# A change to a kernel

A Trainium2 kernel in raw Bass. Each change is traced through the code before it is run; then its result is given, and at the end why.

## The inputs

From the reference program:

~~~python
kernel_name = 'mk_decoder_postln_d1_seqx_r4_3a8886'
~~~

The reference program's inputs, by name, type and shape:

~~~text
x: float32 [8, 256, 512]
ctx_2048: float32 [8, 256, 512]
mask_Bx1xSxS_fk0: float32 [8, 1, 256, 256]
L0_attn_w_qkv: float32 [4096, 512]
L0_attn_w_gate: float32 [2048, 512]
L0_attn_w_beta: float32 [16, 512]
L0_attn_w_alpha: float32 [16, 512]
L0_attn_log_A: float32 [16]
L0_attn_dt_bias: float32 [16]
L0_attn_conv_w: float32 [4096, 1, 4]
L0_attn_rms_w: float32 [128]
L0_attn_w_out: float32 [512, 2048]
L0_xattn_Wq: float32 [512, 512]
L0_xattn_Wk: float32 [512, 512]
L0_xattn_Wv: float32 [512, 512]
L0_xattn_Wo: float32 [512, 512]
L0_xattn_gate: float32 [1, 32, 1, 1]
L0_ffn_w_router: float32 [512]
L0_ffn_wq: float32 [512, 2048]
L0_ffn_bq: float32 [2048]
L0_ffn_wk: float32 [512, 1024]
L0_ffn_bk: float32 [1024]
L0_ffn_wv: float32 [512, 1024]
L0_ffn_bv: float32 [1024]
L0_ffn_wo: float32 [2048, 512]
L0_ffn_w_gate: float32 [512, 2048]
L0_ffn_w_up: float32 [512, 2048]
L0_ffn_w_down: float32 [2048, 512]
L0_ffn_ln1_w: float32 [512]
L0_ffn_ln2_w: float32 [512]
~~~

## The kernel

This version passes the check below. Parts that the changes do not touch are left out, as marked.

~~~python
import itertools
from contextlib import ExitStack
import numpy as np
import concourse.bass as bass
from concourse import mybir
F32 = mybir.dt.float32
ALU = mybir.AluOpType
ACT = mybir.ActivationFunctionType
AX_X = mybir.AxisListType.X
P = 128
B, S, D = 8, 256, 512
TOK = B * S
NT = TOK // P
KC = D // P
GH, VH = 8, 2
NH = GH * VH
NC = S // P
UNITS = GH * B
# ... lines 19 to 21 left out
def wait(engine, sem, value):
    if not isinstance(value, int) or value > 0:
        engine.wait_ge(sem, value)
class Space:
    def __init__(self, nc, stack, prefix, sem_stack=None):
        self.nc, self.stack, self.prefix, self.sems = nc, stack, prefix, []
        self.sem_stack = sem_stack or stack
    def sb(self, name, shape, dtype=F32):
        return self.stack.enter_context(self.nc.sbuf_tensor(self.prefix + name, shape, dtype))
    def bank(self, name):
        return self.stack.enter_context(self.nc.psum_tensor(self.prefix + name, [P, 512], F32))
    def sem(self, name):
        made = self.sem_stack.enter_context(self.nc.semaphore(self.prefix + name))
        self.sems.append(made)
        return made
PAIRS_B = B // 2
DOUBLES = GH * PAIRS_B
# ... lines 39 to 49 stand in the diff
        packed = a.sb("packed", [P, LOW + 2, TR])
        scan_in = a.sb("scan_in", [P, VH * SPAN])
        beta_cols = a.sb("beta_cols", [P, NT * NH])
        w_ba = a.sb("w_ba", [P, KC, 2 * NH])
        log_a, dt_bias, neg_a = a.sb("log_a", [P, NH]), a.sb("dt_bias", [P, NH]), a.sb("neg_a", [P, NH])
# ... lines 55 to 67 stand in the diff
        kq_p = a.sb("kq_p", [P, 2, 2, VH, 2, P])
        first = a.sb("first", [P, 2 * VH * NC, TR])
# ... lines 70 to 92 left out
        stats, moments = a.sb("stats", [P, 4, 6]), a.sb("moments", [P, PAIRS_B, 4, 2])
        ln_den, ln_eps = a.sb("ln_den", [P, PAIRS_B, 4]), a.sb("ln_eps", [P, 1])
# ... lines 95 to 99 left out
        bank_p = [a.bank(f"p{n}") for n in range(2)]
# ... lines 101 to 104 left out
        sem = a.sem
# ... lines 106 to 113 left out
        ln_measured, ln_averaged, ln_rooted, ln_inverted, ln_made_rows = (sem(n) for n in (
# ... lines 115 to 118 left out
        qk_ready, squared, summed, v_ready, gate_ready = (sem(n) for n in (
# ... lines 120 to 123 left out
        kq_done, turned, tok_copied = sem("kq_done"), sem("turned"), sem("tok_copied")
# ... lines 125 to 132 left out
        w0_done, u0_made, across_done, ks_done, r1_made, w1_done, u1_made = (sem(n) for n in (
            "w0_done", "u0_made", "across_done", "ks_done", "r1_made", "w1_done", "u1_made"))
# ... lines 135 to 140 stand in the diff
            return of_chunk.rearrange("p i h (g j) -> p i h g j", j=VH)[:, :, :, :, j]
        def unit_cols(tile, c, j):
# ... lines 143 to 149 left out
        def pe_slot(pe, w, project, solve, post):
            par, oth, nxt = w % 2, (w + 1) % 2, w + 1
            batch, group = nxt % PAIRS_B, nxt // PAIRS_B
            def proj(m, k0, k1):
                bank = bank_p[m % 2]
                if k0 == 0:
                    pe.wait_ge(w_loaded[m], 16 * (group + 1))
                    if m < 2:
                        wait(pe, gate_ready, 2 * nxt - 1 + m)
# ... lines 159 to 165 left out
            def sums():
# ... lines 167 to 171 left out
                for n, i in enumerate(BLOCK):
                    pe.matmul(bank_m[1][i, 0:S], ones[:, :], qk_sq[:, n // 2, n % 2, :], start=True, stop=True).then_inc(summed, 1)
# ... lines 174 to 188 left out
            def turn_tokens():
# ... lines 190 to 197 left out
                mm.then_inc(turned, 1)
# ... lines 199 to 320 left out
            def turn_logits():
                pe.wait_ge(logits_copied, 1)
                for q in range(4):
                    mm = pe.transpose(bank_g[:, q * P:(q + 1) * P], logits[:, q * P:(q + 1) * P], ident)
                mm.then_inc(logits_turned, 1)
            def turn_alpha():
                pe.wait_ge(alpha_made, 1)
# ... lines 328 to 333 stand in the diff
                proj(1, 0, KC)
# ... lines 335 to 337 left out
                for k in range(KC):
                    for n, i in enumerate(BLOCK):
                        mm = pe.matmul(bank_f[i, :], w_ba[:, k, :], x_t[:, k, n * WINDOW:(n + 1) * WINDOW], start=(k == 0),
# ... lines 341 to 353 left out
            if solve:
                products()
                across()
# ... lines 357 to 362 stand in the diff
            if solve:
# ... lines 364 to 379 stand in the diff
                g_step(2)
            if post:
# ... lines 382 to 401 stand in the diff
                f32_step()
# ... lines 403 to 421 left out
        def act_slot(act, w, project, solve, post):
# ... lines 423 to 428 left out
            def silu_qk(m):
                wait(act, conv_step, 12 * nxt + 3 * (m + 1))
                wait(act, kq_p_made, w)
                act.activation(qk[:, oth, m], acc[:, m], ACT.Silu).then_inc(qk_ready, 1)
            def silu_v(j):
                wait(act, conv_step, 12 * nxt + 3 * (j + 3))
                wait(act, turned, w + 1)
                act.activation(v_t[:, j], acc[:, j], ACT.Silu).then_inc(v_ready, 1)
            def silu_gate(j):
# ... lines 438 to 440 left out
                act.activation(gate[:, oth, :, j, :], bank_p[j][:].rearrange("p (e n) -> p e n", e=2), ACT.Silu)\
                    .then_inc(gate_ready, 1)
# ... lines 443 to 448 stand in the diff
                silu_qk(0)
                silu_qk(1)
                act.wait_ge(qk_ready, 2)
                act.activation(qk_sq[:].rearrange("p m e n -> p (m e n)"), qk[:, oth].rearrange("p m e n -> p (m e n)"),
# ... lines 453 to 458 left out
                act.activation(small, u, ACT.Ln, bias=1.0).then_inc(ln_made, 1)
# ... lines 460 to 467 left out
                act.activation(k_norm[:], k_den[:], ACT.Sqrt).then_inc(k_rooted, 1)
# ... lines 469 to 474 left out
            if solve:
                wait(act, turned, w + 1)
                wait(act, k_rooted, w + 1)
                for e in range(2):
                    for c in range(NC):
                        op = act.activation(v_tok[:, par, e, :, c, :],
                                            bank_n[e][:].rearrange("p (j c n) -> p j c n", j=VH, c=NC)[:, :, c, :], ACT.Copy,
                                            scale=k_norm[:, e, c:c + 1])
                op.then_inc(tok_copied, 1)
            if post:
                wait(act, w0_done, w)
                wait(act, gam_made, w)
                for e in range(2):
                    for j in range(VH):
                        at = bank_g[:, (e * VH + j) * P:(e * VH + j + 1) * P]
# ... lines 490 to 495 stand in the diff
                tap(1)
                silu_qk(0)
            if post:
                wait(act, w1_done, w)
                for e in range(2):
                    for j in range(VH):
# ... lines 502 to 507 stand in the diff
                wait(act, summed, 4 * nxt)
                act.activation(qk_sq[:].rearrange("p m e n -> p (m e n)"), qk[:, oth].rearrange("p m e n -> p (m e n)"),
                               ACT.Square).then_inc(squared, 1)
            if post:
                wait(act, o_squared, w - 1)
                for e in range(2):
                    wait(act, o_done, 2 * (w - 1) + e + 1)
                    for j in range(VH):
                        for c in range(NC):
                            n = j * NC + c
# ... lines 518 to 523 stand in the diff
                act.activation(k_norm[:], k_den[:], ACT.Sqrt).then_inc(k_rooted, 1)
            if post:
                wait(act, den_made, w)
                act.activation(rms_den[:], rms_den[:], ACT.Sqrt).then_inc(rooted, 1)
            if w - 2 >= DOUBLES - PAIRS_B:
                measure(w - 2 - DOUBLES + PAIRS_B)
# ... lines 530 to 542 left out
            if solve:
                wait(act, g64_done, w + 1)
                act.activation(y_full[0:2 * TR, par, :, 2 * TR:P], bank_g[0:2 * TR, :].rearrange("p (n m) -> p n m", n=EA),
                               ACT.Copy, scale=-1.0).then_inc(y64_made, 1)
        def dve_slot(v, w, project, solve, post):
            par, oth, nxt = w % 2, (w + 1) % 2, w + 1
            group = nxt // PAIRS_B
            def conv(m, first=1, end=TAPS):
                wait(v, tapped, 4 * nxt + m + 1)
                to = acc[:, m % 2]
                bank = bank_p[m % 2][:].rearrange("p (e n) -> p e n", e=2)
                for d in range(first, end):
                    if d > 1:
                        wait(v, conv_step, 12 * nxt + 3 * m + d - 1)
                    v.scalar_tensor_tensor(out=to[:, :, d:S], in0=bank[:, :, 0:S - d], scalar=taps[:, group, m, TAPS - 1 - d:TAPS - d],
                                           in1=to[:, :, d:S], op0=ALU.mult, op1=ALU.add).then_inc(conv_step, 1)
            def scan(e):
                wait(v, alpha_loaded, 48 * (nxt + 1))
                wait(v, kq_p_made, w + 1)
                v.tensor_tensor_scan(decay[:, e], alpha[:, e], scan_in[:, :], 0.0, ALU.mult, ALU.add).then_inc(decay_made, 1)
            def copy_sums():
                wait(v, summed, 4 * (nxt + 1))
# ... lines 565 to 584 left out
            def mask(s):
# ... lines 586 to 598 left out
            def decays_from_logits():
# ... lines 600 to 609 left out
                for j in range(VH):
                    bias = dt_bias[:].rearrange("p (g j) -> p g j", j=VH)[:, None, None, :, j].to_broadcast([P, 4, 2, GH])
# ... lines 612 to 636 left out
            def average(n):
# ... lines 638 to 641 left out
                for t in range(4):
                    v.bn_aggr(moments[:, n, t, :], stats[:, t, :]).then_inc(ln_averaged, 1)
            def normalise(n):
                wait(v, ln_rooted, n + 1)
                v.reciprocal(ln_den[:, n, :], ln_den[:, n, :]).then_inc(ln_inverted, 1)
                wait(v, ln_inverted, n + 1)
# ... lines 648 to 653 stand in the diff
                decays_from_logits()
                copy_sums()
# ... lines 656 to 695 left out
            if solve:
                mask(2)
# ... lines 698 to 700 left out
                join(2)
            if project:
# ... lines 703 to 708 stand in the diff
                copy_sums()
            if solve:
# ... lines 711 to 714 left out
            if solve:
                mask(4)
# ... lines 717 to 741 left out
            if post:
                wait(v, gate_ready, 2 * w)
                for e in range(2):
                    wait(v, o_turned, 2 * (w - 1) + e + 1)
# ... lines 746 to 751 stand in the diff
                wait(v, f64_done, w + 1)
                v.tensor_copy(f_64[2 * TR:P].rearrange("p n m -> p (n m)"), bank_f[2 * TR:P, :]).then_inc(f64_taken, 1)
# ... lines 754 to 758 left out
            if w == DOUBLES:
                v.wait_ge(y_added, 4 * DOUBLES)
# ... lines 761 to 790 left out
        with nc.Block() as block:
            @block.sync
            def _(sp):
                for n in range(4):
                    at = slice(n * WINDOW, (n + 1) * WINDOW)
                    sp.dma_start(x_t[:, :, at], sources["x_t"][:, :, at]).then_inc(x_loaded[n], 16)
                    if n == 0:
                        for m in range(2):
                            sp.dma_start(w_g[:, :, m, :], w_in[0][:, :, m * P:(m + 1) * P]).then_inc(w_loaded[m], 16)
                        sp.dma_start(taps[:], conv_w.rearrange("g p m n -> p g m n")).then_inc(taps_loaded, 16)
                        sp.dma_start(w_ba[:], sources["w_ba"]).then_inc(ba_loaded, 16)
                        sp.dma_start(ident, sources["ident"]).then_inc(ident_loaded, 16)
                for to, source in ((log_a, "log_a"), (dt_bias, "dt_bias")):
                    sp.dma_start(to[:], sources[source]).then_inc(gates_loaded, 16)
                for m in range(2, 6):
                    sp.dma_start(w_g[:, :, m, :], w_in[0][:, :, m * P:(m + 1) * P]).then_inc(w_loaded[m], 16)
                for to, source in ((rms, "rms_w"), (packed, "packed"), (scan_in, "scan_in")):
                    sp.dma_start(to[:], sources[source]).then_inc(consts, 16)
                sp.wait_ge(rows_made, 1)
                sp.dma_start(alpha_dram.rearrange("(a p) m -> p a m", a=2), alpha_rows).then_inc(stored, 16)
                sp.wait_ge(stored, 16)
                sp.wait_ge(zeroed, 1)
                def rows(w):
                    wait(sp, decay_made, 2 * w)
                    source = alpha_dram[8 * w:8 * w + 8, :].rearrange("(x c) m -> c x m", c=NC)
                    to = alpha[:].rearrange("p e (j n) -> p (e j) n", j=VH)
                    for at, c, skip in ((1, 0, 1), (P + 1, 1, 1), (S + 1, 1, 0)):
                        sp.dma_start(to[:, :, at:at + P - skip], source[c][:, skip:P].partition_broadcast(P)).then_inc(alpha_loaded, 16)
                for w in range(DOUBLES):
                    rows(w)
                    if w == 0:
                        sp.dma_start(tokens[:], sources["x_tok"]).then_inc(tokens_loaded, 16)
                        for to, source in ahead[0]:
                            sp.dma_start(to, source).then_inc(ahead[2], 16)
                    if w and w % PAIRS_B == 0:
                        for m in range(6):
                            wait(sp, projected, 6 * (w - 1) + m + 1)
                            sp.dma_start(w_g[:, :, m, :], w_in[w // PAIRS_B][:, :, m * P:(m + 1) * P]).then_inc(w_loaded[m], 16)
# ... lines 829 to 837 stand in the diff
                slots(pe, pe_slot)
# ... lines 839 to 843 left out
            def _(v):
                v.memset(ln_eps[:], LN_EPS)
                v.memset(ones[:], 1.0).then_inc(set_up, 1)
# ... lines 847 to 852 stand in the diff
                g.memset(x_half[:], 0.0)
# ... lines 854 to 858 left out
ROWS = B * SEL
# ... lines 860 to 866 left out
XT = D // P
PAIRS = XH // 2
QT = S // P
# ... lines 870 to 876 stand in the diff
    with ExitStack() as stack:
# ... lines 878 to 890 stand in the diff
        probs_t = a.sb("probs_t", [P, 2, 4, 2, KT, P])
# ... lines 892 to 895 left out
        attn_t = a.sb("attn_t", [P, 2, XT, P])
        w_router = a.sb("w_router", [P, D])
        before = a.sb("before", [P, NC, S])
        all_ones = a.sb("all_ones", [P, P])
        stats, moments = a.sb("stats", [P, NT, 6]), a.sb("moments", [P, B, NC, 2])
        ln_den, ln_eps = a.sb("ln_den", [P, B, NC]), a.sb("ln_eps", [P, 1])
# ... lines 902 to 911 left out
        bank_o, bank_p = a.bank("o"), a.bank("p")
        sem = a.sem
        ones_set, gains_made = sem("ones_set"), sem("gains_made")
        ctx_loaded, mask_loaded, mask_guarded = sem("ctx_loaded"), sem("mask_loaded"), sem("mask_guarded")
# ... lines 916 to 919 left out
        turned = [sem(f"turned{j}") for j in range(2)]
# ... lines 921 to 925 left out
        pair_measured, pair_averaged, pair_rooted, pair_inverted, pair_made = (sem(n) for n in (
            "pair_measured", "pair_averaged", "pair_rooted", "pair_inverted", "pair_made"))
# ... lines 928 to 934 stand in the diff
        BEHIND = ("ak0", "ak1", "ak1", "q0", "q1", "v0", "out1", "out1", "v1", "k0", "k1", "av0", "av0", "av1", "out0", "out0")
# ... lines 936 to 970 left out
        ring = [*bank_s, bank_t[0], bank_t[1], bank_o, bank_p]
        for n, use in enumerate(order):
            dve = use[0] in BY_DVE
            count[dve] += 1
            at = n % 8 if n < len(PROJECT) else 7
# ... lines 976 to 982 stand in the diff
            q, t = divmod(g % (QT * XT), XT)
            return g // (QT * XT) % 2, q, t, v % 2
        def pe_make(pe, use, first=True, last=True):
            what, at = use
            bank = bank_of[use]
            halves_now = [h for h in range(2) if (first, last)[h]]
            quarters_now = [k for k in range(KC) if (first, last)[k // 2]]
            if first:
# ... lines 991 to 1004 left out
            if what in ("x0", "x1"):
                for k in range(KC):
                    mm = pe.transpose(bank[:, k * P:(k + 1) * P], tokens[:, NC * at + int(what[-1]), k * P:(k + 1) * P], ident)
            elif what in ("q0", "q1"):
                wait_taken(pe, ("x1", at))
                mm = project(w_q, int(what[-1]), x_b)
            elif what in ("k0", "k1"):
# ... lines 1012 to 1024 stand in the diff
                mm = pe.matmul(bank[:, 0:S], all_ones[:, :], diag[:].rearrange("p c n -> p (c n)"), start=True, stop=True)
            elif what == "count":
                wait(pe, chosen_made, at + 1)
                pe.matmul(bank[:, 0:NC], counts[:, SEL:SEL + P], chosen[:, at, :], start=True, stop=False)
                mm = pe.matmul(bank[:, 0:NC], all_ones[:, :], chosen_before[:, at, :], start=False, stop=True)
            else:
                wait(pe, normed, XT * (at + 1))
# ... lines 1032 to 1035 left out
        def pe_all(pe):
            def score(v):
                if v % HALVES == 0:
                    wait(pe, rotated, 2 * (v // HALVES + 1))
                    wait(pe, keyed, 2 * (v // HALVES + 1))
                    wait_taken(pe, ("ak1", v // HALVES))
# ... lines 1042 to 1047 left out
            def turn_probs(v):
                for i in range(4):
# ... lines 1050 to 1057 left out
                    mm.then_inc(turned[i % 2], 1)
            def weigh(v):
# ... lines 1060 to 1064 left out
                if v % HALVES == 0:
                    wait_taken(pe, ("av1", v // HALVES))
# ... lines 1067 to 1076 left out
            wait_taken(pe, ("av1", 0))
            wait_taken(pe, ("k1", 0))
# ... lines 1079 to 1088 left out
        def act_take(act, use):
# ... lines 1090 to 1092 left out
            bank = bank_of[use]
# ... lines 1094 to 1110 left out
        def root(act, b):
            wait(act, averaged, QT * (b + 1))
            act.activation(ln_den[:, b, :], moments[:, b, :, 1], ACT.Sqrt, bias=ln_eps[:, 0:1]).then_inc(ln_rooted, 1)
        def act_all(act):
            def exps(v):
                for i in range(4):
                    wait(act, topped, 4 * v + i + 1)
                    for kind in range(2):
                        at = probs[:, v % 3, i, kind, :]
                        op = act.activation(at, at, ACT.Exp, bias=low[:, v % 3, i, kind:kind + 1], scale=-1.0)
                    op.then_inc(exped, 1)
            def copy(v, m):
                wait(act, turned[0], 2 * v + m + 1)
# ... lines 1124 to 1134 stand in the diff
                copy(u, 0)
                if ended(u, 0):
# ... lines 1137 to 1148 left out
        def dve_take(v, use):
# ... lines 1150 to 1152 left out
            bank = bank_of[use]
            if what in ("q0", "q1", "k0", "k1"):
# ... lines 1155 to 1160 left out
                v.transpose(raw[:, 2 * m:2 * m + 2, :].rearrange("p t n -> p (t n)"), bank[:, :]).then_inc(taken_dve, 1)
            elif what == "count":
                wait(v, made, made_at[use])
                v.tensor_copy(seat[:, at, :], bank[:, 0:NC]).then_inc(taken_dve, 1)
# ... lines 1165 to 1169 left out
            else:
# ... lines 1171 to 1173 left out
                v.tensor_tensor(tokens[:, at, :], tokens[:, at, :], bank[:, :], ALU.add).then_inc(taken_dve, 1)
                wait_taken(v, use)
                v.bn_stats(stats[:, at, :], tokens[:, at, :]).then_inc(added, 1)
                wait(v, added, at + 1)
                v.bn_aggr(moments[:, at // QT, at % QT, :], stats[:, at, :]).then_inc(averaged, 1)
        def turn_back(v, what, b):
            m = int(what[-1])
            wait(v, spun, 4 * b + (0 if what[0] == "q" else 2) + m + 1)
            if what[0] == "q":
                v.transpose(by_sin[:, m].rearrange("p t n -> p (t n)"), raw[:, 2 * m:2 * m + 2, :].rearrange("p t n -> p (t n)"))\
                    .then_inc(unspun, 1)
                return
            for t in (2 * m, 2 * m + 1):
                op = v.transpose(keys[:, b % 2, t, 0, :], raw[:, t, :])
            op.then_inc(keyed, 1)
# ... lines 1189 to 1213 left out
        def normalise_pair(v):
# ... lines 1215 to 1219 left out
            for t in tiles:
                v.bn_aggr(moments[:, t // NC, t % NC, :], stats[:, t, :]).then_inc(pair_averaged, 1)
            wait(v, pair_rooted, 1)
            v.reciprocal(ln_den[:, B - 2:B, :], ln_den[:, B - 2:B, :]).then_inc(pair_inverted, 1)
# ... lines 1224 to 1228 left out
        def rate(v, b):
            wait(v, ln_rooted, b + 1)
            v.reciprocal(ln_den[:, b, :], ln_den[:, b, :]).then_inc(ln_inverted, 1)
            wait(v, ln_inverted, b + 1)
            for c in range(NC):
                at = tokens[:, NC * b + c, :]
                v.tensor_scalar(at, at, moments[:, b, c, 0:1], ln_den[:, b, c:c + 1], ALU.subtract, ALU.mult).then_inc(row_normed, 1)
# ... lines 1236 to 1263 left out
        def dve_all(dve):
            def tops(v, *pairs):
                if v % HALVES == 0 and pairs[0] == 0:
                    wait(dve, mask_guarded, v // HALVES + 1)
                wait(dve, turned[0], 2 * (v - 2))
                wait(dve, turned[1], 2 * (v - 2))
                par, q, t, h = place(v)
                for i in pairs:
                    wait(dve, scored, 4 * v + i + 1)
                    for kind in range(2):
                        op = dve.tensor_tensor_reduce(out=probs[:, v % 3, i, kind, :], in0=bank_s[i][:, kind * S:(kind + 1) * S],
                                                      in1=mask[:, par, q, :] if kind == 0 else zeros[:, :], scale=-1.0,
                                                      scalar=-LOWEST_F32, op0=ALU.add, op1=ALU.min,
                                                      accum_out=low[:, v % 3, i, kind:kind + 1])
                    op.then_inc(topped, 1)
            def copy(v, m):
# ... lines 1280 to 1290 stand in the diff
                    choose(dve, u // HALVES - 2)
# ... lines 1292 to 1314 left out
            for use in TAIL:
                dve_take(dve, use)
                if use[0] == "out":
                    rate(dve, B - 1)
                if use[0] == "spread":
                    choose(dve, B - 1)
            wait(dve, picked, B)
        with nc.Block() as block:
            @block.sync
            def _(sp):
# ... lines 1325 to 1331 stand in the diff
                for b in range(B):
                    load(b)
                    if b == 0:
                        for to, source in ((w_router[:], choice_sources[0]), (before[:], choice_sources[1]), (counts[:], choice_sources[2])):
                            sp.dma_start(to, source).then_inc(choice_loaded, 16)
                        for old in used:
# ... lines 1338 to 1348 stand in the diff
            def _(v):
                v.memset(zeros[:], 0.0).then_inc(zeros_set, 1)
                v.memset(ln_eps[:], LN_EPS)
                v.memset(all_ones[:], 1.0)
# ... lines 1353 to 1359 stand in the diff
                dve_all(v)
                v.wait_ge(taken_dve, count[True])
# ... lines 1362 to 1368 stand in the diff
                for b in range(B):
                    g.wait_ge(mask_loaded, 16 * (b + 1))
                    at = mask[:, b % 2]
                    g.tensor_scalar(at, at, LOWEST_F32, None, ALU.max).then_inc(mask_guarded, 1)
                    for what in ("q0", "q1", "spread", "k0", "k1"):
# ... lines 1374 to 1399 left out
def ffn_phase(nc, used, tokens, chosen_rows, tables_dram, causal_dram, ln_dram, bias_dram, w_qkv_dram, w_o_dram, w_gu_dram, w_down_dram,
              ident, out):
    pick, labels, counts = chosen_rows
    with ExitStack() as stack:
# ... lines 1404 to 1414 left out
        sem = a.sem
        small_loaded, bias_loaded = sem("small_loaded"), sem("bias_loaded")
        qkv_loaded = [sem(f"qkv_loaded{m}") for m in range(8)]
        bias = tall[:, 0:8, :].rearrange("p m n -> p (m n)")
        f = Space(nc, stack, "fb_")
        update = f.sb("update", [P, RT, D])
# ... lines 1421 to 1428 left out
        raw, rotated = work[:, 0:2], work[:, 2:4]
# ... lines 1430 to 1446 left out
        bank = [f.bank(f"b{n}") for n in range(8)]
# ... lines 1448 to 1453 left out
        sem = f.sem
# ... lines 1455 to 1458 left out
        projected, biased, multiplied, rotary_done, turned, copied = (sem(n) for n in (
# ... lines 1460 to 1475 left out
        with nc.Block() as block:
            @block.sync
            def _(sp):
                for to, source in ((table, tables_dram), (ln, ln_dram), (causal, causal_dram)):
                    sp.dma_start(to[:], source).then_inc(small_loaded, 16)
                for m in range(8):
                    sp.dma_start(wide[:, :, m * D:(m + 1) * D], w_qkv_dram[:, :, m * D:(m + 1) * D]).then_inc(qkv_loaded[m], 16)
                    if m == 0:
                        sp.dma_start(bias, bias_dram.partition_broadcast(P)).then_inc(bias_loaded, 16)
# ... lines 1485 to 1491 left out
                for t in range(NT):
                    sp.wait_ge(base_made, t + 1)
                    sp.dma_start(out[t], tokens[:, t, :]).then_inc(base_stored, 16)
                sp.wait_ge(base_stored, 16 * NT)
            @block.tensor
            def _(pe):
                def turn_rows(n, r):
                    pe.wait_ge(scaled, RT * n + r + 1)
                    to = bank_h if n == 0 else bank_n
# ... lines 1501 to 1605 left out
            def _(act):
# ... lines 1607 to 1620 left out
                for n, (m, r) in enumerate(STEPS[:TURNED]):
                    act.wait_ge(turned, n + 1)
                    to = q_t[:, 4 * m:4 * m + 4] if m < 4 else k_t[:, 4 * (m - 4):4 * (m - 3)]
# ... lines 1624 to 1658 left out
            def _(v):
                def normalise(n, r, source, weight):
# ... lines 1661 to 1665 left out
                    to = bank_h if n == 0 else bank_n
# ... lines 1667 to 1682 left out
                for n, (m, r) in enumerate(STEPS):
                    v.wait_ge(projected, n + 1)
                    if n < TURNED:
                        to = raw[:, n % 2, :]
                        wait(v, multiplied, 3 * (n - 1))
                    else:
                        to = val[:, r, (m - 6) * D:(m - 5) * D]
# ... lines 1690 to 1817 left out
    return dict(ident=eye, packed=np.ascontiguousarray(packed), scan_in=np.ascontiguousarray(np.concatenate([one, one], 1)))
def host_cross(i):
    f = lambda a: np.ascontiguousarray(a)
    w = lambda n: f(i[n].reshape(4, 128, 512).transpose(1, 0, 2))
    return dict(
        xw_q=w("L0_xattn_Wq"), xw_k=w("L0_xattn_Wk"), xw_v=w("L0_xattn_Wv"), xw_o=w("L0_xattn_Wo"),
        ctx_t=f(i["ctx_2048"].reshape(2048, 512).T.reshape(4, 128, 2048).transpose(1, 0, 2)),
        mask=f(i["mask_Bx1xSxS_fk0"].reshape(8, 2, 128, 256).transpose(0, 2, 1, 3)),
# ... lines 1826 to 1850 left out
    before = np.stack([(pos[None, :] < (p + 128 * c)[:, None]) for c in range(2)], 1).astype(np.float32)
# ... lines 1852 to 1857 left out
    return dict(before=before, counts=np.ascontiguousarray(counts), f_table=np.ascontiguousarray(table),
                causal=np.ascontiguousarray(causal.reshape(2, 128, 256).transpose(1, 0, 2)))
def build_program(nc, d, alpha_dram, out):
    with ExitStack() as stack:
        a = Space(nc, stack, "")
        tokens = a.sb("tokens", [P, NT, D])
        ident = a.sb("ident", [P, P])
        pick = a.sb("pick", [P, NC, B, SEL])
        labels = a.sb("labels", [P, B, NC, 2])
        counts = a.sb("counts", [P, SEL + P + NC + RT])
        chosen_rows = (pick, labels, counts)
        with ExitStack() as turned:
            t = Space(nc, turned, "", stack)
            x_t = t.sb("x_t", [P, KC, TOK])
            cos, sin = t.sb("cos", [P, S]), t.sb("sin", [P, S])
            halves = t.sb("halves", [P, 2])
# ... lines 1874 to 1884 stand in the diff
def kernel(**inputs):
# ... lines 1886 to 1893 left out
    alpha_dram = nc.dram_tensor("alpha_rows", (UNITS * VH * NC, P), F32).ap()
# ... lines 1895 to 1898 left out
~~~

## The check

Each version is built for the chip and then run in the instruction-level simulator with its race detector on. The run must end, and the outputs must be finite and agree with the reference within bounds. A version can fail by a data race, a semaphore race, a deadlock, NaN or inf, wrong values, a read of memory that it has not written, or a refusal by the build. The simulator fills memory that was never written with NaN and refuses most reads of bytes that still belong to an earlier tile.

## Change 1, to the kernel above

~~~diff
--- before.py
+++ after.py
@@ -39,11 +39,16 @@
 LOW = 4
 TR = 32
 SPAN = 2 * P + P + 1
-def delta_phase(nc, sem_stack, tokens, x_t, ident, sources, alpha_dram, ahead):
+def delta_phase(nc, sem_stack, tokens, x_t, ident, sources, alpha_dram, ahead, room, first_batch):
     w_in, conv_w, w_out = sources["w_in"], sources["conv_w"], sources["w_out"]
     with ExitStack() as stack:
         a = Space(nc, stack, "dr_", sem_stack)
-        w_g = a.sb("w_g", [P, KC, 6, P])
+        x_b, ctx_b, raw, keys, cross_weights, weights_loaded, first_ctx = first_batch
+        w_g = room[0][:, 0:KC * 6 * P].rearrange("p (k m n) -> p k m n", k=KC, m=6)
+        acc = room[0][:, KC * 6 * P:KC * 6 * P + 4 * S].rearrange("p (a b n) -> p a b n", a=2, b=2)
+        qk_sq = room[1][:, 0:4 * S].rearrange("p (a b n) -> p a b n", a=2, b=2)
+        v_t = room[1][:, 4 * S:8 * S].rearrange("p (a b n) -> p a b n", a=VH, b=2)
+        alpha = room[2][:, :].rearrange("p (a n) -> p a n", a=2)
         taps = a.sb("taps", [P, GH, 4, TAPS])
         wo_g = a.sb("wo_g", [P, VH, D])
         rms = a.sb("rms", [P, 1])
@@ -55,13 +60,9 @@
         ones = a.sb("ones", [P, TR])
         sum_rows = a.sb("sum_rows", [P, S])
         eps = a.sb("eps", [P, 1])
-        alpha = a.sb("alpha", [P, 2, VH * SPAN])
         decay = a.sb("decay", [P, 2, VH * SPAN])
         dec_gam = a.sb("dec_gam", [P, 2, VH, NC, P])
-        acc = a.sb("acc", [P, 2, 2, S])
         qk = a.sb("qk", [P, 2, 2, 2, S])
-        qk_sq = a.sb("qk_sq", [P, 2, 2, S])
-        v_t = a.sb("v_t", [P, VH, 2, S])
         gate = a.sb("gate", [P, 2, 2, VH, S])
         n_mat = a.sb("n_mat", [P, 2 * VH * NC, P])
         qk_dec = a.sb("qk_dec", [P, 2, 2, VH, NC, P])
@@ -135,6 +136,10 @@
         o_done, o_squared, den_made, rooted, inverted, o_normed = (sem(n) for n in (
             "o_done", "o_squared", "den_made", "rooted", "inverted", "o_normed"))
         o_turned, gated_made, y_done, y_added = sem("o_turned"), sem("gated_made"), sem("y_done"), sem("y_added")
+        early_made, early_act, early_dve, ctx_ready = (sem(n) for n in ("early_made", "early_act", "early_dve", "ctx_ready"))
+        EARLY = ("x0", "x1", "ak0", "ak1", "q0", "q1")
+        def early_bank(what):
+            return bank_p[EARLY.index(what) % 2]
         WINDOW = 4 * P
         def logit_of(first, c, j):
             of_chunk = bank_g[:, :].rearrange("p (h c i n) -> p i h c n", h=2, c=NC, i=4)[:, :, :, c, first:first + NH]
@@ -328,6 +333,31 @@
                 for n in range(2):
                     mm = pe.transpose(bank_f[:, n * P:(n + 1) * P], alpha_cols[:, n * P:(n + 1) * P], ident)
                 mm.then_inc(alpha_turned, 1)
+            def ahead_of_cross(what, first=True, last=True):
+                n = EARLY.index(what)
+                bank = early_bank(what)
+                if n == 0:
+                    pe.wait_ge(gate_ready, 2 * DOUBLES)
+                    pe.wait_ge(ln_made_rows, 4)
+                elif first and n > 1:
+                    pe.wait_ge(early_act, n - 1)
+                if what in ("x0", "x1"):
+                    for k in range(KC):
+                        mm = pe.transpose(bank[:, k * P:(k + 1) * P], tokens[:, n, k * P:(k + 1) * P], ident)
+                else:
+                    if what == "ak0" and first:
+                        pe.wait_ge(weights_loaded[1], 16)
+                        pe.wait_ge(ctx_ready, 16)
+                    if what == "q0" and first:
+                        pe.wait_ge(weights_loaded[0], 16)
+                    weight, source = (cross_weights[1], ctx_b) if what[0] == "a" else (cross_weights[0], x_b)
+                    for h in [h for h in range(2) if (first, last)[h]]:
+                        m = 2 * (n % 2) + h
+                        for k in range(KC):
+                            mm = pe.matmul(bank[:, h * S:(h + 1) * S], weight[:, k, m * P:(m + 1) * P], source[:, k, :],
+                                           start=(k == 0), stop=(k == KC - 1))
+                if last:
+                    mm.then_inc(early_made, 1)
             if w < 0:
                 pe.wait_ge(x_loaded[0], 16)
                 proj(0, 0, KC)
@@ -357,6 +387,10 @@
                 turn_tokens()
             if post:
                 post_w0()
+            if w == DOUBLES - 1:
+                ahead_of_cross("x0")
+            if w == DOUBLES:
+                ahead_of_cross("q1", True, False)
             if project:
                 proj(0, 0, KC)
                 proj(1, 0, 1)
@@ -364,16 +398,24 @@
                 f_step(1)
             if post:
                 post_carry()
+            if w == DOUBLES - 1:
+                ahead_of_cross("x1")
+            if w == DOUBLES:
+                ahead_of_cross("q1", False, True)
             if project:
                 proj(1, 1, 2)
             if solve:
                 g_step(1)
+            if w == DOUBLES - 1:
+                ahead_of_cross("ak0", True, False)
             if project:
                 proj(1, 2, KC)
             if solve:
                 f_step(2)
             if post:
                 post_w1()
+            if w == DOUBLES - 1:
+                ahead_of_cross("ak0", False, True)
             if project:
                 proj(2, 0, 2)
             if solve:
@@ -382,20 +424,28 @@
                 post_o()
             if solve:
                 f_step(3)
+            if w == DOUBLES - 1:
+                ahead_of_cross("ak1", True, False)
             if project:
                 proj(2, 2, KC)
                 sums()
             if solve:
                 g_step(3)
+            if w == DOUBLES - 1:
+                ahead_of_cross("ak1", False, True)
             if project:
                 proj(3, 0, 2)
                 turn_sums()
             if solve:
                 f_step(4)
+            if w == DOUBLES - 1:
+                ahead_of_cross("q0", True, False)
             if project:
                 proj(3, 2, KC)
             if solve:
                 g_step(4)
+            if w == DOUBLES - 1:
+                ahead_of_cross("q0", False, True)
             if project:
                 proj(4, 0, 3)
             if solve:
@@ -443,6 +493,16 @@
             def measure(n):
                 wait(act, ln_averaged, 4 * (n + 1))
                 act.activation(ln_den[:, n, :], moments[:, n, :, 1], ACT.Sqrt, bias=ln_eps[:, 0:1]).then_inc(ln_rooted, 1)
+            def take_early(what):
+                n = EARLY.index(what)
+                bank = early_bank(what)
+                act.wait_ge(early_made, n + 1)
+                if what[0] == "x":
+                    op = act.activation(x_b[:, :, n * P:(n + 1) * P], bank[:].rearrange("p (k n) -> p k n", k=KC), ACT.Copy)
+                else:
+                    m = n % 2
+                    op = act.activation(keys[:, 0, 2 * m:2 * m + 2, 1, :], bank[:].rearrange("p (m n) -> p m n", m=2), ACT.Copy)
+                op.then_inc(early_act, 1)
             if w < 0:
                 tap(0)
                 tap(1)
@@ -490,6 +550,9 @@
                         act.activation(u0d[:, e, j, :], at, ACT.Copy, scale=gam_end[:, oth, e, j:j + 1])
                         op = act.activation(u0[:, e, j, :], at, ACT.Copy, scale=gam[:, oth, e, j, 0:1])
                 op.then_inc(u0_made, 1)
+            if w == DOUBLES - 1:
+                take_early("x0")
+                take_early("x1")
             if project:
                 tap(0)
             if project:
@@ -502,6 +565,8 @@
                         at = bank_m[0][:, (e * VH + j) * P:(e * VH + j + 1) * P]
                         op = act.activation(u1[:, e, j, :], at, ACT.Copy, scale=gam[:, oth, e, j, 1:2])
                 op.then_inc(u1_made, 1)
+            if w == DOUBLES - 1:
+                take_early("ak0")
             if project:
                 silu_qk(1)
                 wait(act, qk_ready, 2 * (nxt + 1))
@@ -518,6 +583,8 @@
                             op = act.activation(junk[:, e, n, :], bank_n[e][:, n * P:(n + 1) * P], ACT.Square,
                                                 accum_out=sumsq[:, e, j, c:c + 1])
                 op.then_inc(o_squared, 1)
+            if w == DOUBLES - 1:
+                take_early("ak1")
             if project:
                 tap(2)
                 wait(act, gam_step, 2 * nxt + 1)
@@ -648,6 +715,11 @@
                 for t in range(4):
                     at = tokens[:, 4 * n + t, :]
                     v.tensor_scalar(at, at, moments[:, n, t, 0:1], ln_den[:, n, t:t + 1], ALU.subtract, ALU.mult).then_inc(ln_made_rows, 1)
+            def take_early(what):
+                n = EARLY.index(what)
+                m = n % 2
+                v.wait_ge(early_made, n + 1)
+                v.transpose(raw[:, 2 * m:2 * m + 2, :].rearrange("p t n -> p (t n)"), early_bank(what)[:, :]).then_inc(early_dve, 1)
             if w < 0:
                 conv(0)
                 conv(1)
@@ -703,6 +775,8 @@
                 scan(1)
             if finished >= 0:
                 average(finished)
+            if w == DOUBLES:
+                take_early("q1")
             if solve:
                 mask(3)
             if project:
@@ -746,6 +820,8 @@
                     v.scalar_tensor_tensor(out=gated[:, e].rearrange("p j n -> p (j n)"), in0=bank_m[e][:, :], scalar=rms[:, 0:1],
                                            in1=gate[:, oth, e].rearrange("p j n -> p (j n)"), op0=ALU.mult, op1=ALU.mult)\
                         .then_inc(gated_made, 1)
+            if w == DOUBLES - 1:
+                take_early("q0")
             if finished >= 0:
                 normalise(finished)
             if solve:
@@ -829,9 +905,11 @@
                     if w % PAIRS_B == 1:
                         wait(sp, y_done, 4 * (w - 1))
                         sp.dma_start(wo_g[:], w_out[w // PAIRS_B]).then_inc(w_out_loaded, 16)
+                sp.wait_ge(summed, 4 * DOUBLES)
+                sp.dma_start(ctx_b, first_ctx).then_inc(ctx_ready, 16)
                 sp.wait_ge(projected, 6 * DOUBLES)
-                for to, source in ahead[1]:
-                    sp.dma_start(to, source).then_inc(ahead[2], 16)
+                for to, source, done in ahead[1]:
+                    sp.dma_start(to, source).then_inc(done, 16)
             @block.tensor
             def _(pe):
                 pe.wait_ge(set_up, 1)
@@ -847,6 +925,7 @@
                 v.wait_ge(taps_loaded, 16)
                 slots(v, dve_slot)
                 v.wait_ge(ln_made_rows, 4 * (PAIRS_B - 1))
+                v.wait_ge(early_dve, 2)
             @block.gpsimd
             def _(g):
                 g.memset(alpha[:], 0.0).then_inc(zeroed, 1)
@@ -870,7 +949,7 @@
 KT = S // P
 HALVES = QT * PAIRS // 2
 LOWEST_F32 = -3.4028234663852886e38
-def cross_phase(nc, sem_stack, used, tokens, ctx_dram, mask_dram, weights, tables, tables_loaded, ident, chosen_rows, choice_sources):
+def cross_phase(nc, sem_stack, used, shared, tokens, ctx_dram, mask_dram, weights, tables, tables_loaded, ident, chosen_rows, choice_sources):
     pick, labels, counts = chosen_rows
     w_q, w_k, w_v, w_o = weights
     cos, sin, halves, gate_in = tables
@@ -878,13 +957,10 @@
         a = Space(nc, stack, "xa_", sem_stack)
         gains = a.sb("gains", [P, XT, 2])
         zeros = a.sb("zeros", [P, S])
-        x_b = a.sb("x_b", [P, KC, S])
-        ctx_b = a.sb("ctx_b", [P, KC, S])
+        x_b, ctx_b, raw, keys, weights_loaded = shared
         mask = a.sb("mask", [P, 2, QT, S])
-        raw = a.sb("raw", [P, XT, S])
         by_sin = a.sb("by_sin", [P, 2, 2, S])
         q_pair = a.sb("q_pair", [P, 2, XT, 2, S])
-        keys = a.sb("keys", [P, 2, XT, 2, S])
         val = a.sb("val", [P, 2, 2, KT, PAIRS, 3, XD])
         probs = a.sb("probs", [P, 3, 4, 2, S])
         low = a.sb("low", [P, 3, 4, 2])
@@ -928,7 +1004,8 @@
         diag_made, owned, tied, ranked, chosen_made, slotted, picked = (sem(n) for n in (
             "diag_made", "owned", "tied", "ranked", "chosen_made", "slotted", "picked"))
         LAST = HALVES * B
-        PROJECT = ("x0", "x1", "q0", "q1", "ak0", "ak1", "k0", "k1", "v0", "v1", "av0", "av1")
+        DONE = {(what, 0) for what in ("x0", "x1", "q0", "q1", "ak0", "ak1")}
+        PROJECT = ("k0", "k1", "v0", "v1", "av0", "av1")
         BACK = {6: "q0", 7: "q1", 12: "k0", 13: "k1"}
         HALF = {"ak0", "ak1", "q0", "q1", "v0", "v1", "k0", "k1", "av0", "av1", "out0", "out1"}
         BETWEEN = ("ak0", "x0", None, "x1", "q0", "q1", "v0", None, "count", "v1", "k0", "k1", None, "av1", "spread", None)
@@ -976,7 +1053,7 @@
             made_at[use], taken_at[use], bank_of[use], previous[use] = n + 1, count[dve], ring[at], last_on.get(at)
             last_on[at] = use
         def wait_taken(engine, use):
-            if use:
+            if use and use not in DONE:
                 wait(engine, taken_dve if use[0] in BY_DVE else taken_act, taken_at[use])
         def place(v):
             g = v // 2
@@ -1012,13 +1089,13 @@
                 wait_taken(pe, ("x1", at))
                 mm = project(w_k, int(what[-1]), x_b)
             elif what in ("ak0", "ak1"):
-                wait(pe, ctx_loaded, 16 * (at + 1))
+                wait(pe, ctx_loaded, 16 * at)
                 mm = project(w_k, int(what[-1]), ctx_b)
             elif what in ("v0", "v1"):
                 wait_taken(pe, ("x1", at))
                 mm = values(int(what[-1]), x_b)
             elif what in ("av0", "av1"):
-                wait(pe, ctx_loaded, 16 * (at + 1))
+                wait(pe, ctx_loaded, 16 * at)
                 mm = values(int(what[-1]), ctx_b)
             elif what == "spread":
                 wait(pe, diag_made, at + 1)
@@ -1124,11 +1201,10 @@
                 wait(act, weighed, 4 * (v - 1))
                 act.activation(probs_t[:, v % 2, 2 * m].rearrange("p k t n -> p (k t n)"), bank_t[0][:, :], ACT.Copy)\
                     .then_inc(copied[0], 1)
+            wait(act, pair_averaged, 2 * NC)
+            act.activation(ln_den[:, B - 2:B, :], moments[:, B - 2:B, :, 1], ACT.Sqrt, bias=ln_eps[:, 0:1]).then_inc(pair_rooted, 1)
             for use in order[:len(PROJECT)]:
                 act_take(act, use)
-                if use == ("x1", 0):
-                    wait(act, pair_averaged, 2 * NC)
-                    act.activation(ln_den[:, B - 2:B, :], moments[:, B - 2:B, :, 1], ACT.Sqrt, bias=ln_eps[:, 0:1]).then_inc(pair_rooted, 1)
             act.activation(gains[:].rearrange("p t h -> p (t h)"), gate_in[:, :], ACT.Tanh).then_inc(gains_made, 1)
             exps(0)
             for u in range(LAST):
@@ -1280,11 +1356,13 @@
                 wait(dve, turned[1], 2 * v + m + 1)
                 wait(dve, weighed, 4 * (v - 1))
                 dve.tensor_copy(probs_t[:, v % 2, 2 * m + 1].rearrange("p k t n -> p (k t n)"), bank_t[1][:, :]).then_inc(copied[1], 1)
+            turn_back(dve, "q0", 0)
+            turn_back(dve, "q1", 0)
             for use in order[:len(PROJECT)]:
                 dve_take(dve, use)
-                if use[0] in ("q1", "k1"):
-                    turn_back(dve, use[0][0] + "0", 0)
-                    turn_back(dve, use[0][0] + "1", 0)
+                if use[0] == "k1":
+                    turn_back(dve, "k0", 0)
+                    turn_back(dve, "k1", 0)
             tops(0, 0, 1, 2, 3)
             for u in range(LAST):
                 if u % HALVES == 0 and u > HALVES:
@@ -1325,7 +1403,7 @@
                 def load(b):
                     if b:
                         wait(sp, made, made_at["av1", b - 1])
-                    sp.dma_start(ctx_b[:], ctx_dram[:, :, b * S:(b + 1) * S]).then_inc(ctx_loaded, 16)
+                        sp.dma_start(ctx_b, ctx_dram[:, :, b * S:(b + 1) * S]).then_inc(ctx_loaded, 16)
                     if b > 1:
                         wait(sp, topped, 4 * HALVES * (b - 1))
                     sp.dma_start(mask[:, b % 2], mask_dram[b]).then_inc(mask_loaded, 16)
@@ -1338,11 +1416,11 @@
                             sp.sem_clear(old)
             @block.tensor
             def _(pe):
-                pe.wait_ge(tables_loaded, 16 * 8)
+                pe.wait_ge(tables_loaded, 16 * 6)
                 pe_all(pe)
             @block.scalar
             def _(act):
-                act.wait_ge(tables_loaded, 16 * 8)
+                act.wait_ge(tables_loaded, 16 * 6)
                 act.wait_ge(choice_set, 1)
                 act_all(act)
             @block.vector
@@ -1353,7 +1431,7 @@
                 v.memset(chosen_before[:], 0.0).then_inc(choice_set, 1)
                 v.wait_ge(choice_set, 1)
                 normalise_pair(v)
-                v.wait_ge(tables_loaded, 16 * 8)
+                v.wait_ge(tables_loaded, 16 * 6)
                 v.wait_ge(zeros_set, 1)
                 v.wait_ge(choice_loaded, 16 * 3)
                 v.tensor_copy(labels[:, :, :, 1], counts[:, None, SEL + P:SEL + P + NC].to_broadcast([P, B, NC]))
@@ -1362,7 +1440,7 @@
             @block.gpsimd
             def _(g):
                 g.memset(val[:].rearrange("p a b k n t d -> p (a b k n) t d")[:, :, 1, :], 1.0).then_inc(ones_set, 1)
-                g.wait_ge(tables_loaded, 16 * 8)
+                g.wait_ge(tables_loaded, 16 * 6)
                 n = 0
                 by_half = lambda x: x.rearrange("p t (g a d) -> p t g a d", a=2, d=8)
                 of_tile = lambda x: x[:].rearrange("p (g a d) -> p g a d", a=2, d=8)
@@ -1874,11 +1952,19 @@
             gate_in = t.sb("gate_in", [P, 2 * XT])
             tables = (cos, sin, halves, gate_in)
             weights = [x_t[:, n, :].rearrange("p (k n) -> p k n", k=KC) for n in range(4)]
-            cross_loaded = t.sem("cross_loaded")
+            room = [t.sb("room0", [P, 4 * KC * S]), t.sb("room1", [P, 2 * KC * S]), t.sb("room2", [P, 2 * VH * SPAN])]
+            x_b = room[1][:, KC * S:2 * KC * S].rearrange("p (k n) -> p k n", k=KC)
+            ctx_b = room[1][:, 0:KC * S].rearrange("p (k n) -> p k n", k=KC)
+            raw = room[2][:, 0:XT * S].rearrange("p (t n) -> p t n", t=XT)
+            keys = room[0][:, :].rearrange("p (a t k n) -> p a t k n", a=2, t=XT, k=2)
+            cross_loaded = Space(nc, stack, "", stack).sem("cross_loaded")
+            weights_loaded = [t.sem(f"weights_loaded{n}") for n in range(2)]
+            first_batch = (x_b, ctx_b, raw, keys, weights, weights_loaded, d["ctx_t"][:, :, 0:S])
             ahead = ([(to[:], d[source]) for to, source in zip(tables, ("x_cos", "x_sin", "x_halves", "x_gate"))],
-                     [(to, d[source]) for to, source in zip(weights, ("xw_q", "xw_k", "xw_v", "xw_o"))], cross_loaded)
-            used = delta_phase(nc, turned, tokens, x_t, ident[:], d, alpha_dram, ahead)
-            used = cross_phase(nc, stack, used, tokens, d["ctx_t"], d["mask"], weights, tables, cross_loaded, ident[:], chosen_rows,
+                     [(to, d[source], done) for to, source, done in zip(weights, ("xw_q", "xw_k", "xw_v", "xw_o"),
+                                                                     weights_loaded + [cross_loaded] * 2)], cross_loaded)
+            used = delta_phase(nc, turned, tokens, x_t, ident[:], d, alpha_dram, ahead, room, first_batch)
+            used = cross_phase(nc, stack, used, (x_b, ctx_b, raw, keys, weights_loaded), tokens, d["ctx_t"], d["mask"], weights, tables, cross_loaded, ident[:], chosen_rows,
                         (d["w_router"], d["before"], d["counts"]))
         ffn_phase(nc, used, tokens, chosen_rows, d["f_table"], d["causal"], d["f_ln"], d["f_bias"], d["fw_qkv"], d["fw_o"], d["fw_gu"],
                   d["fw_down"], ident[:], out)
~~~

### Trace

1. The hunks in order:
   - `delta_phase` gains `room, first_batch`. w_g, acc, qk_sq, v_t and alpha become views of room0..2.
   - Four new semaphores, `EARLY`, and `early_bank` on bank_p.
   - PE: `ahead_of_cross`, called in slots 31 and 32.
   - Act: `take_early` writes x_b and keys.
   - DVE: `take_early` writes raw.
   - SP: ctx_b load, with separate semaphores for the first two weights.
   - Cross: x_b, ctx_b, raw and keys are shared; PROJECT shrinks from 12 to 6; DONE is added; ctx_loaded counts fall by 16; pair_rooted and the q turn_backs move to the front; tables_loaded drops from 8 to 6.
   - Build: the rooms, the semaphores and the calls.

2. Layouts. room0 has 4·4·256 = 4096 floats: w_g takes 0..3071, acc 3072..4095, and keys all 4096, with keys[:,0] at 0..2047. room1 has 2048: qk_sq and ctx_b share 0..1023, v_t and x_b share 1024..2047. room2 has 2·2·385 = 1540: alpha takes all, raw 0..1023. Every view is contiguous within its partition and every size matches. Delta's space is unchanged (3072+3·1024+1540 = 7684). Cross goes from 7168 to 7684 floats, about 2 KiB more. Its total cannot be formed because tile lines are left out, so a small space risk remains.

3. Does x0 overwrite a bank still being read? DOUBLES = 32, and the last projection (nxt = 31) runs in slot 30. `pe.wait_ge(gate_ready, 2 * DOUBLES)` needs 64, that is, both silu_gate reads of the last double. Those are the last readers of bank_p[0] and bank_p[1], since proj(4) and proj(5) followed the conv reads. Tokens: `pe.wait_ge(ln_made_rows, 4)` needs normalise(0), which wrote rows 0..3. measure(0) runs at w = 30 by `w - 2 >= DOUBLES - PAIRS_B`, and the final wait of 12 fits three normalise calls at 30, 31 and 32. PE's x0 in slot 31 therefore waits only for slot 30 work.

4. Bank alternation: ak0 (n=2, bank 0) waits early_act 1, meaning x0 is taken. ak1 (bank 1) waits 2, q0 waits 3, q1 waits 4. Each frees exactly its own bank, and q0's 3 also covers both halves of x_b. The halves h = 0 and h = 1 each run start to stop before the next, so the second `start` clears bits of a finished group only; the Trainium skill's page on PSUM says bits, not data, are cleared. `then_inc(early_made)` comes once per use, on `last`: values 1..6.

5. Is x_b written while v_t is still read? In slot 31 Act has passed `wait(act, turned, w + 1)` = 32 in its solve part, before take_early("x0"). That is the last turn_tokens, and its increment rides the last transpose. The TensorE page states that matmuls complete in program order, so v_t's reads are over.

6. ctx_b over qk_sq: SP waits summed 4·32 = 128. `sums` increments 4 per projected double, so 128 is the final total and implies that the last qk_sq Square was read. PE then waits ctx_ready 16 before ak0. The printed lines show no other reader of qk_sq.

7. keys[:,0] over w_g: Act writes after early_made 3, which PE issues after its gate_ready wait and hence after every projection. The w_g DMAs were waited on through w_loaded by PE. acc lies in keys[:,1], which is first written in cross. This is ordered.

8. raw over alpha: q0 and q1 are written on DVE in slots 31 and 32. The last scan(1) was on DVE in slot 30, after alpha_loaded 48·32, so no alpha DMA remains. The write waits early_made 5, long after the scan, whose result decay_made the later work consumes.

9. Weights: `weights_loaded + [cross_loaded] * 2` gives q and k their own semaphores; PE waits [1] for ak0 and [0] for q0, matching cross_weights[1] and [0]. cross_loaded now receives 4 tables plus 2 weights, so 6·16. The x_t overwrite still follows projected 192.

10. Deadlock in slot 31? Act order: u0, x0, x1, u1, ak0, o_squared, ak1. PE order: post_w0, x0, f_step(1), post_carry, x1, g_step(1), ak0 half, f_step(2), post_w1, ak0 half, post_o, f_step(3), ak1 halves. u0 precedes post_carry's need, x1 is made before w1_done, and ak0's last half after post_w1 matches its place after u1. PE's wait early_act 1 is met before u1. ak1 is taken after the o squares, and no printed PE wait before ak1 needs a later Act line. DVE's q0 sits after mask(4) and the gated products, while q0's last half on PE follows g_step(4), whose printed DVE feeders come earlier.

11. Slot 32: q1 completes on PE after post_carry. DVE takes q1 after average(2), before lines 711 onward. Could post_carry need a DVE result placed later? By name it follows u0_made, which is Act's, and r1_made belongs to post_w1, after q1 is made. The bodies are left out, but no printed line closes a cycle.

12. Phase end: DVE waits early_dve 2. Act's four takes are covered by PE's wait early_act 4 before q1. ctx_ready was waited on by PE, so clearing the delta semaphores in cross races with nothing.

13. Cross order: six uses take ring[0..5]: k0,k1,v0,v1 on bank_s and av0,av1 on bank_t. The waits on av1 and k1 before scoring still cover those banks. wait_taken with a DONE use returns without a lookup. The ring entry for bank_p starts with `last_on.get` None, which wait_taken accepts. Left-out lines that index taken_at directly, if any, cannot be checked.

14. ctx_loaded: load(0) skips ctx and load(1) gives 16, so `16 * at` holds at 0, 16, up to 112. The dma is indented under `if b`, after the av1 wait.

15. Moved code: Act waits pair_averaged first, after choice_set 1, which DVE raises before normalise_pair; DVE's pair_rooted wait is then met. turn_back q0 and q1 wait spun 1 and 2 from gpsimd, which needs raw (ready), the tables and the mask, none of them behind DVE's new position. The later k0 and k1 turn_backs keep their order, with raw's q data consumed before as in the prior sequence.

16. Weighing: the riskiest access is Act's x_b and keys write over the delta buffers in slot 31. `wait(act, turned, w + 1)` and PE's `gate_ready, 2 * DOUBLES` close it. What remains is unseen: the cross space total, a direct taken_at lookup, and post_carry's waits. None shows a fault on the printed lines, so the forecast is that the version passes.

Verdict before the run: it passes the check (chance of passing: 80 in 100).

### Result

The version failed with a semaphore race.

~~~text
SemaphoreRace: SP (I-21241) increments semaphore 207:xa_mask_loaded from 16 to 32 and is not ordered after Pool (I-35661)'s wait for it >= 16, which can be met by SP (I-21134) (incremented it to 16) and also by this update: on hardware the wait may pass after either.
~~~

## Trying a fix

The message concerns two mask loads. SP's I-21134 is load(0), raising `mask_loaded` to 16; SP's I-21241 is load(1), raising it to 32. Pool's first `g.wait_ge(mask_loaded, 16 * (b + 1))` counts only the first. load(1) waits only for `made_at["av1", 0]`, a PE count. Change 1 shortened `PROJECT` from 12 uses to 6, so av1 falls from the twelfth use to the sixth. All six now take banks for the first time, without the reuse waits behind x0, x1, q0 and q1 that likely carried the old order. Neither Pool's wait nor the first load's completion now precedes the second increment. `mask_guarded` reaches b only after Pool's wait for 16·b, so SP waiting for it in load(b) orders every batch. The printed `ctx_loaded` waits are PE's own, ahead of av1, and need nothing.

~~~diff
--- before.py
+++ after.py
@@ -1405,4 +1405,5 @@
                         wait(sp, made, made_at["av1", b - 1])
                         sp.dma_start(ctx_b, ctx_dram[:, :, b * S:(b + 1) * S]).then_inc(ctx_loaded, 16)
+                        wait(sp, mask_guarded, b)
                     if b > 1:
                         wait(sp, topped, 4 * HALVES * (b - 1))
~~~

Pool raises `mask_guarded` to b after waiting for `mask_loaded` 16·b, so load(b)'s increment follows that wait. The next guard needs load(b)'s mask, so it cannot race the new SP wait. Guard b depends on mask b - 1 and Pool's earlier batches, none of which should need load(b), and the context load stays in front. No space is added. A second fault hidden behind this message, from the shorter PROJECT, is the main risk. Chance of passing: 77 in 100.

The patched version passed the check.

The run confirms that one SP wait removes the reported race and that no deadlock or second fault follows; the patched version was not run on a chip. It cures the fault. The next mask load can no longer overlap the previous mask's guard. The failing run reported batch 1 alone, so the need for the wait at later batches is not proven. That reuse waits behind x0, x1, q0 and q1 carried the old order remains a guess.

## Why change 1 failed

The deciding rule: an increment that a wait did not count, and by which the wait can also be met, is safe only if it is ordered after that wait or after the increments that the wait counted. It comes from how a wait for at least a count works. SP's second mask increment had neither order.

Before the change, av1 was entry 11 of `order`, on `ring[3]` after q1. The printed lines do not show what ordered the mask loads then, or whether that place in `order` was part of it.

A chip could be harmed (not run). The Trainium skill's DMA page says two DMAs in flight on one semaphore can fill a count of 16 between them. No printed line makes `load(1)` wait for the first mask to land, so Pool could guard a partly landed mask.

The trace in hindsight. Step 14 is where the omission lies; what it says of ctx_loaded is true. It noted the ctx DMA "after the av1 wait" and stopped. The mask DMA, later in the same function, got no question: does made at av1 hold the second mask back until Pool has passed its wait for the first, or until the first mask has landed?

Step 13 had the needed fact: six uses on ring[0..5]. It did not draw out that none of those entries has an earlier use in `order`, which should have sent the reader to every wait on made. Step 15 named the mask only as something Pool needs for spun, not as a semaphore whose later increments need a bound.

Step 16 consequently ranked the x_b and keys writes as riskiest and listed only unseen lines as remaining. That weighing, and the forecast of a pass drawn from it, were false: `load` and Pool's wait are both printed. In the patched version the one missing bound is supplied, and the buffer sharing that step 16 feared passes the check as the change wrote it.

To carry over. When a change removes work or bank reuse ahead of an increment that paces a DMA loop, recheck every semaphore that the loop raises: its next increment must still be ordered after the consumer's wait for the previous value, or after the increments that the wait counted.
